# A change to a kernel

A Trainium2 kernel in raw Bass. Each change is traced through the code before it is run; then its result is given, and at the end why.

## The kernel

This version passes the check below. Parts that the changes do not touch are left out, as marked.

~~~python
from contextlib import ExitStack
import concourse.bass as bass
from concourse import mybir
ALU = mybir.AluOpType
ACT = mybir.ActivationFunctionType
AX = mybir.AxisListType
F32 = mybir.dt.float32
F32R = mybir.dt.float32r
I32 = mybir.dt.int32
P = 128
HEADS = 8
EPS = 1e-5
MASKED = -1000000.0
LOWEST = -3.0e38
RSQRT_MAGIC = 0x5F3759DF
NEWTON = 3
NEWTON_OPS = 4
def block(nc, x, cond, mask, ln_w, ln_b, Wq, bq, Wk, bk, Wv, bv, W_emb, b_emb, ln2_w, ln2_b, W_out, b_out, out):
    B, S, D = x.shape
    TE = cond.shape[1]
    T = S // P
    C = D // P
    DH = D // HEADS
    HC = P // DH
    KE = TE // P
    ME = 2 * D // P
# ... lines 27 to 30 left out
    with ExitStack() as ctx:
        def sb(name, shape, dt=F32):
            return ctx.enter_context(nc.sbuf_tensor(name, shape, dt))
        def sem(name):
            return ctx.enter_context(nc.semaphore(name))
        bank = [ctx.enter_context(nc.psum_tensor(f"bank{n}", [P, 512], F32)) for n in range(8)]
        K_BANKS = [0, 1]
        QV_BANKS = [2, 3, 4, 5]
        KT_BANKS = [0, 1]
        YT_BANKS = [6, 7]
        QT_BANKS = [2, 3]
        ATT_BANK = 0
        XT_BANKS = [4, 5]
        O_BANKS = [0, 1]
        Y_BANKS = [1, 2, 3, 6]
        LAST_O_BANKS = [2, 3, 4, 5]
        COLS_BANK, COND_T_BANK, BIAS_COL_BANK, BIAS_ROW_BANK = 0, 1, 7, 6
        EMB_BANK = 7
        ident = sb("ident", [P, P])
        head_block = sb("head_block", [P, HC, DH])
        ones = sb("ones", [P, P], F32R)
        wk_raw = sb("wk_raw", [P, C, D])
        wk_hi, wk_lo = sb("wk_hi", [P, C, D], F32R), sb("wk_lo", [P, C, D], F32R)
        wqv_raw = sb("wqv_raw", [P, C, 2 * D])
        wqv_hi, wqv_lo = sb("wqv_hi", [P, C, 2 * D], F32R), sb("wqv_lo", [P, C, 2 * D], F32R)
        wo_raw = sb("wo_raw", [P, C, D])
        wo_hi, wo_lo = sb("wo_hi", [P, C, D], F32R), sb("wo_lo", [P, C, D], F32R)
        vectors = [("ln_w", ln_w, C), ("ln_b", ln_b, C), ("bk", bk, C), ("ln2_w", ln2_w, C), ("ln2_b", ln2_b, C),
                   ("b_emb", b_emb, ME)]
        VR = sum(rows for _, _, rows in vectors)
        vec_rows, vec_cols = sb("vec_rows", [VR, P]), sb("vec_cols", [P, VR])
        col, at = {}, 0
        for name, _, rows in vectors:
            col[name] = vec_cols[:, at:at + rows]
            at += rows
        ln_w_col, ln_b_col, bk_in, ln2_w_col, ln2_b_col, b_emb_col = (
            col[name] for name in ("ln_w", "ln_b", "bk", "ln2_w", "ln2_b", "b_emb"))
        bk_col = sb("bk_col", [P, C])
        bqv_in = sb("bqv_in", [1, 2 * D])
        bqv_row = sb("bqv_row", [1, 2 * D])
        bqv_parts = sb("bqv_parts", [P, 2 * D], F32R)
        bo_all = sb("bo_all", [P, D])
        w_emb = sb("w_emb", [P, KE, 2 * D])
        cond_sb, cond_tanh, cond_silu2 = sb("cond_sb", [B, TE]), sb("cond_tanh", [B, TE]), sb("cond_silu2", [B, TE])
        cond_T = sb("cond_T", [P, KE, B])
        emb_T = sb("emb_T", [P, ME, B])
        half_gain, half_shift = sb("half_gain", [P, C, B]), sb("half_shift", [P, C, B])
        mod_scale, mod_shift = sb("mod_scale", [P, C, B]), sb("mod_shift", [P, C, B])
# ... lines 79 to 81 left out
        stats1, mv1, var1, rstd1, newt1 = (sb("stats1", [P, T, 6]), sb("mv1", [P, T, 2]), sb("var1", [P, T]),
                                           sb("rstd1", [P, T]), sb("newt1", [P, T]))
# ... lines 84 to 100 left out
        h_hi, h_lo = sb("h_hi", [P, C, S], F32R), sb("h_lo", [P, C, S], F32R)
        last_h_hi, last_h_lo = sb("last_h_hi", [P, C, S], F32R), sb("last_h_lo", [P, C, S], F32R)
        x_in, half_x_in, mask_in, stored = sem("x_in"), sem("half_x_in"), sem("mask_in"), sem("stored")
        cond_in, wk_in, wqv_in, wo_in, rows_in, bias_rows_in, emb_in, maskcol_in, bo_in = (
            sem("cond_in"), sem("wk_in"), sem("wqv_in"), sem("wo_in"), sem("rows_in"), sem("bias_rows_in"), sem("emb_in"),
            sem("maskcol_in"), sem("bo_in"))
        ident_zero, ident_ready, consts_ready = sem("ident_zero"), sem("ident_ready"), sem("consts_ready")
        cols_mm, cols_ready = sem("cols_mm"), sem("cols_ready")
        w_hi_ready, w_lo_ready, newton_step = sem("w_hi_ready"), sem("w_lo_ready"), sem("newton_step")
        bias_col_mm, bias_row_mm, bias_step, bias_ready = (
            sem("bias_col_mm"), sem("bias_row_mm"), sem("bias_step"), sem("bias_ready"))
        cond_tanh_ready, cond_silu_ready, cond_T_mm, cond_T_ready, emb_mm, emb_step, mod_ready = (
            sem("cond_tanh_ready"), sem("cond_silu_ready"), sem("cond_T_mm"), sem("cond_T_ready"), sem("emb_mm"),
            sem("emb_step"), sem("mod_ready"))
        xT_mm, k_mm, qv_mm, kT_mm, qT_mm, att_mm, y_mm, yT_mm, o_mm = (
            sem("xT_mm"), sem("k_mm"), sem("qv_mm"), sem("kT_mm"), sem("qT_mm"), sem("att_mm"), sem("y_mm"),
# ... lines 117 to 127 left out
        mask_ready, newton1_step, rstd1_ready, newton2_step, rstd2_ready, yhat_ready, h_lo_ready, x_biased = (
            sem("mask_ready"), sem("newton1_step"), sem("rstd1_ready"), sem("newton2_step"), sem("rstd2_ready"),
            sem("yhat_ready"), sem("h_lo_ready"), sem("x_biased"))
# ... lines 131 to 133 left out
        def await_then(eng, semaphore, value):
            eng.wait_ge(semaphore, value)
            eng.sem_inc(passed, 1)
        @program.sync
        def _(sp):
            def load_x(n):
                sp.dma_start(x_all[:, bass.ds(n, 1)].rearrange("p a t d -> p (a t d)"),
                             x_rows[bass.ds(n, 1)].rearrange("a p n -> (a p) n")).then_inc(x_in, 16)
            def load_mask(n):
                sp.dma_start(mask_raw[:], mask_rows[bass.ds(n, 1)].broadcast_to([P, S])).then_inc(mask_in, 16)
            def store(n):
                sp.wait_ge(out_ready, n * C + C)
                sp.dma_start(out_rows[bass.ds(n, 1)].rearrange("a p n -> (a p) n"),
                             x_all[:, bass.ds(n, 1)].rearrange("p a t d -> p (a t d)")).then_inc(stored, 16)
            half = T // 2
            for b, arrived in enumerate((half_x_in, x_in)):
                sp.dma_start(x_all[:, 0, b * half:(b + 1) * half, :].rearrange("p t d -> p (t d)"),
                             x_rows[0][:, b * half * D:(b + 1) * half * D]).then_inc(arrived, 16)
            row = 0
            for _, vector, rows in vectors:
                sp.dma_start(vec_rows[row:row + rows, :], vector.rearrange("(c p) -> c p", p=P)).then_inc(rows_in, 16)
                row += rows
            sp.dma_start(wk_raw[:], Wk.rearrange("(c p) n -> p c n", p=P)).then_inc(wk_in, 16)
            sp.dma_start(wqv_raw[:, :, 0:D], Wq.rearrange("(c p) n -> p c n", p=P)).then_inc(wqv_in, 16)
            sp.dma_start(wqv_raw[:, :, D:2 * D], Wv.rearrange("(c p) n -> p c n", p=P)).then_inc(wqv_in, 16)
            sp.dma_start(bqv_in[:, 0:D], bq.rearrange("(a d) -> a d", a=1)).then_inc(bias_rows_in, 16)
            sp.dma_start(bqv_in[:, D:2 * D], bv.rearrange("(a d) -> a d", a=1)).then_inc(bias_rows_in, 16)
            load_mask(0)
            sp.dma_start(mask_col[:], mask.rearrange("b (p t) o -> p b (t o)", t=T)).then_inc(maskcol_in, 16)
            sp.dma_start(bo_all[:], b_out.rearrange("(a d) -> a d", a=1).broadcast_to([P, D])).then_inc(bo_in, 16)
            sp.wait_ge(x_in, 16)
            load_x(1)
            sp.dma_start(w_emb[:], W_emb.rearrange("(k p) n -> p k n", p=P)).then_inc(emb_in, 16)
            sp.dma_start(wo_raw[:], W_out.rearrange("(c p) n -> p c n", p=P)).then_inc(wo_in, 16)
            sp.wait_ge(mask_ready, 1)
            load_mask(1)
            with sp.Fori(2, B) as n:
                sp.wait_ge(x_in, n * 16)
                load_x(n)
            sp.wait_ge(mask_ready, 2)
            load_mask(2)
            with sp.Fori(3, B) as n:
                sp.wait_ge(mask_ready, n)
                load_mask(n)
                store(n - 3)
            for n in range(B - 3, B - 1):
                store(n)
            for b in range(2):
                sp.wait_ge(out_ready, C * (B - 1) + b + 1)
                tiles = slice(b * T // 2, (b + 1) * T // 2)
                sp.dma_start(out_rows[B - 1][:, tiles.start * D:tiles.stop * D],
                             x_all[:, B - 1, tiles].rearrange("p t d -> p (t d)")).then_inc(stored, 16)
            sp.wait_ge(stored, 16 * (B + 1))
        @program.tensor
        def _(pe):
            def split_product(out_ap, stationary, moving, last=None, before=None):
                for c in range(C):
                    if before is not None:
                        before(c)
                    s_hi, s_lo = stationary(c)
                    m_hi, m_lo = moving(c)
                    nc.tensor.matmul(out_ap, lhsT=s_hi, rhs=m_hi, start=c == 0, stop=False)
                    nc.tensor.matmul(out_ap, lhsT=s_hi, rhs=m_lo, start=False, stop=False)
                    ins = nc.tensor.matmul(out_ap, lhsT=s_lo, rhs=m_hi, start=False, stop=c == C - 1 and last is None)
                if last is not None:
                    if before is not None:
                        before(C)
                    ins = nc.tensor.matmul(out_ap, lhsT=last[0], rhs=last[1], start=False, stop=True)
                return ins
            def tokens(t):
                return slice(t * P, (t + 1) * P)
            def channels(c):
                return slice(c * P, (c + 1) * P)
            def first_transpose_x():
                for t in range(T):
                    pe.wait_ge(xhat_ready, t + 1)
                    for c in range(C):
                        ins = nc.tensor.transpose(bank[XT_BANKS[c]][:, tokens(t)], xhat[:, t, channels(c)], ident[:])
                        if t == T - 1:
                            ins.then_inc(xT_mm, 1)
            def transpose_x(n):
                pe.wait_ge(xhat_ready, n * T + T)
                for c in range(C):
                    for t in range(T):
                        ins = nc.tensor.transpose(bank[XT_BANKS[c]][:, tokens(t)], xhat[:, t, channels(c)], ident[:])
                    ins.then_inc(xT_mm, 1)
            def project_k(n):
                pe.wait_ge(xT_lo_ready, n * C + C)
                for m in range(C):
                    if m == 1:
                        pe.wait_ge(y_ready, n * T - T + 1)
                    split_product(bank[K_BANKS[m]][:, :],
                                  lambda c: (wk_hi[:, c, channels(m)], wk_lo[:, c, channels(m)]),
                                  lambda c: (xT_hi[:, c, :], xT_lo[:, c, :])).then_inc(k_mm, 1)
            def first_project_k_hi():
                for m in range(C):
                    for c in range(C):
                        if m == 0:
                            pe.wait_ge(xT_hi_ready, c + 1)
                        for w in (wk_hi, wk_lo):
                            nc.tensor.matmul(bank[K_BANKS[m]][:, :], lhsT=w[:, c, channels(m)], rhs=xT_hi[:, c, :],
                                             start=c == 0 and w is wk_hi, stop=False)
            def first_project_k_lo():
                pe.wait_ge(xT_lo_ready, C)
                for m in range(C):
                    for c in range(C):
                        ins = nc.tensor.matmul(bank[K_BANKS[m]][:, :], lhsT=wk_hi[:, c, channels(m)],
                                               rhs=xT_lo[:, c, :], start=False, stop=c == C - 1)
                    ins.then_inc(k_mm, 1)
            def project_qv(n, t, first):
                def await_bias(c):
                    if c == C:
                        pe.wait_ge(bias_ready, 1)
                if not first and t < 2:
                    pe.wait_ge(y_ready, n * T - T + t + 2)
                split_product(bank[QV_BANKS[t]][:, :],
                              lambda c: (xT_hi[:, c, tokens(t)], xT_lo[:, c, tokens(t)]),
                              lambda c: (wqv_hi[:, c, :], wqv_lo[:, c, :]),
                              last=(ones[:], bqv_parts[:]), before=await_bias if first and t == 0 else None).then_inc(qv_mm, 1)
            def transpose_k(n, out):
                if out:
                    pe.wait_ge(out_ready, n * C - C)
                pe.wait_ge(k_exp_ready, n * C + C)
                for t in range(T):
# ... lines 258 to 260 left out
                    if t % 2 == 1:
                        ins.then_inc(kT_mm, 1)
            def transpose_y(n, first=False):
                if first:
                    pe.wait_ge(emb_step, 1)
                pe.wait_ge(yhat_ready, n * T + T)
                for c in range(C):
# ... lines 268 to 277 left out
            def attend_k_v(n):
# ... lines 279 to 285 left out
                ins.then_inc(att_mm, 1)
            def attend_q(n, first):
                pe.wait_ge(qT_ready, n * C + C)
                for t in range(T):
# ... lines 290 to 297 left out
            def project_out_half(b):
                for t in (2 * b, 2 * b + 1):
                    ins = split_product(bank[O_BANKS[b]][:, (t % 2) * D:(t % 2 + 1) * D],
                                        lambda c: (h_hi[:, c, tokens(t)], h_lo[:, c, tokens(t)]),
                                        lambda c: (wo_hi[:, c, :], wo_lo[:, c, :]))
                ins.then_inc(o_mm, 1)
            def project_out(n):
                pe.wait_ge(h_lo_ready, n * C + C)
                pe.wait_ge(k_masked, n * C + 3 * C)
                for b in range(2):
                    project_out_half(b)
# ... lines 309 to 329 left out
            def bias_columns():
                pe.wait_ge(wk_in, 16)
                for m in range(C):
                    for c in range(C):
                        ins = nc.tensor.matmul(bank[BIAS_COL_BANK][:, m:m + 1], lhsT=wk_raw[:, c, channels(m)],
                                               rhs=ln_b_col[:, c:c + 1], start=c == 0, stop=c == C - 1)
                ins.then_inc(bias_col_mm, 1)
            def bias_row():
                pe.wait_ge(wqv_in, 32)
                for c in range(C):
                    ins = nc.tensor.matmul(bank[BIAS_ROW_BANK][0:1, :], lhsT=ln_b_col[:, c:c + 1],
                                           rhs=wqv_raw[:, c, :], start=c == 0, stop=c == C - 1)
                ins.then_inc(bias_row_mm, 1)
            def transpose_cond():
                pe.wait_ge(cond_silu_ready, 1)
                for k in range(KE):
                    ins = nc.tensor.transpose(bank[COND_T_BANK][:, k * B:(k + 1) * B], cond_silu2[:, k * P:(k + 1) * P],
                                              ident[0:B, 0:B])
                ins.then_inc(cond_T_mm, 1)
            def embed(m):
                pe.wait_ge(emb_in, 16)
                for k in range(KE):
                    ins = nc.tensor.matmul(bank[EMB_BANK][:, m * B:(m + 1) * B], lhsT=w_emb[:, k, m * P:(m + 1) * P],
                                           rhs=cond_T[:, k, :], start=k == 0, stop=k == KE - 1)
                ins.then_inc(emb_mm, 1)
            def step(i, number=2, last=False):
                first, second = number == 0, number == 1
                for t in range(T):
                    if t == 2 and number >= 2:
                        project_out(i - 2)
                    project_qv(i, t, first)
                    if second:
                        embed(t)
                transpose_k(i, number >= 2)
                if not first:
                    transpose_y(i - 1, second)
                transpose_q(i)
                attend_k_v(i)
                if not last:
                    transpose_x(i + 1)
                attend_q(i, first)
                if not last:
                    project_k(i + 1)
            pe.wait_ge(ident_ready, 1)
            pe.wait_ge(rows_in, 16 * len(vectors))
            nc.tensor.transpose(bank[COLS_BANK][:, 0:VR], vec_rows[:], ident[0:VR, 0:VR]).then_inc(cols_mm, 1)
            pe.wait_ge(cols_ready, 1)
            transpose_cond()
            first_transpose_x()
            pe.wait_ge(w_lo_ready, 1)
            pe.wait_ge(cond_T_ready, 1)
            first_project_k_hi()
            bias_row()
            bias_columns()
            first_project_k_lo()
            pe.wait_ge(w_lo_ready, 2)
            step(0, number=0)
            step(1, number=1)
# ... lines 388 to 396 left out
        def _(dve):
            def average(n, stats, mv, step_sem):
                await_then(dve, step_sem, n * 4 + 1)
                for t in range(T):
                    ins = nc.vector.bn_aggr(mv[:, t, :], stats[:, t, :])
                ins.then_inc(step_sem, 1)
            def add_eps(n, mv, var, step_sem):
                dve.wait_ge(step_sem, n * 4 + 2)
                nc.vector.tensor_scalar(var[:], mv[:, :, 1], EPS, None, ALU.add).then_inc(step_sem, 1)
            def halve_bits(n, var, bits, step_sem):
                dve.wait_ge(step_sem, n * 4 + 3)
                nc.vector.tensor_scalar(bits[:], var[:].bitcast(I32), 1, None, ALU.logical_shift_right).then_inc(step_sem, 1)
            def guess(n, bits, rstd, step_sem, seed_sem):
                dve.wait_ge(step_sem, n * 4 + 4)
                nc.vector.tensor_scalar(rstd[:].bitcast(I32), bits[:], -1.0, float(RSQRT_MAGIC), ALU.mult,
                                        ALU.add).then_inc(seed_sem, 1)
            def newton_stages(count, var, rstd, work, ready):
                def square():
                    nc.vector.tensor_tensor(work[:], rstd[:], rstd[:], ALU.mult).then_inc(newton_step, 1)
                def half_product():
                    nc.vector.scalar_tensor_tensor(out=work[:], in0=work[:], scalar=-0.5, in1=var[:], op0=ALU.mult,
                                                   op1=ALU.mult).then_inc(newton_step, 1)
                def correct():
                    return nc.vector.scalar_tensor_tensor(out=rstd[:], in0=work[:], scalar=1.5, in1=rstd[:], op0=ALU.add,
                                                          op1=ALU.mult)
                def stage(s, at):
                    if at or s:
                        dve.wait_ge(newton_step, count + 3 * s + at)
                    (square, half_product)[at]()
                def corrected(s):
                    dve.wait_ge(newton_step, count + 3 * s + 2)
                    correct().then_inc(newton_step if s < NEWTON - 1 else ready, 1)
                return [stage_of for s in range(NEWTON) for stage_of in
                        (lambda s=s: stage(s, 0), lambda s=s: stage(s, 1), lambda s=s: corrected(s))]
            def x_statistics(n, halves=False):
                if halves:
                    dve.wait_ge(half_x_in, 16)
                else:
                    dve.wait_ge(x_in, n * 16 + 16)
                for t in range(T):
                    if halves and t == T // 2:
                        dve.wait_ge(x_in, 16)
                    ins = nc.vector.bn_stats(stats1[:, t, :], x_all[:, bass.ds(n, 1), t, :].rearrange("p a d -> p (a d)"))
                ins.then_inc(ln1_step, 1)
            def x_stages(n):
                return [lambda: average(n, stats1, mv1, ln1_step), lambda: add_eps(n, mv1, var1, ln1_step),
                        lambda: halve_bits(n, var1, bits1, ln1_step), lambda: guess(n, bits1, rstd1, ln1_step, seed1)]
            def y_stages(n):
                return [lambda: average(n, stats2, mv2, ln2_step), lambda: add_eps(n, mv2, var2, ln2_step),
                        lambda: halve_bits(n, var2, bits2, ln2_step), lambda: guess(n, bits2, rstd2, ln2_step, seed2)]
            def normalise_x(n):
                dve.wait_ge(rstd1_ready, n + 1)
                for t in range(T):
                    nc.vector.tensor_scalar(xhat[:, t, :], x_all[:, bass.ds(n, 1), t, :].rearrange("p a d -> p (a d)"),
                                            mv1[:, t, 0:1], rstd1[:, t:t + 1], ALU.subtract, ALU.mult).then_inc(xhat_ready, 1)
            def rest_of_xT(n):
                for c in range(C):
                    dve.wait_ge(xT_hi_ready, n * C + c + 1)
                    nc.vector.tensor_tensor(xT_lo[:, c, :], bank[XT_BANKS[c]][:, :], xT_hi[:, c, :].bitcast(F32),
                                            ALU.subtract).then_inc(xT_lo_ready, 1)
            def mask_k(n, c):
                dve.wait_ge(mask_ready, n + 1)
                await_then(dve, k_mm, n * C + c + 1)
                nc.vector.tensor_tensor_reduce(k_exp[:, c, :], bank[K_BANKS[c]][:, :],
                                               mask_add[:].rearrange("p t s -> p (t s)"), 1.0, LOWEST,
                                               ALU.add, ALU.max, k_max[:, c:c + 1]).then_inc(k_masked, 1)
            def shift_k(n):
                dve.wait_ge(k_masked, n * C + C)
                nc.vector.tensor_tensor(k_shift[:], k_max[:], bk_col[:], ALU.add).then_inc(k_step, 1)
            def bias_k(n):
                dve.wait_ge(k_step, n + 1)
                nc.vector.tensor_tensor(k_bias[:], bk_col[:], k_shift[:], ALU.subtract).then_inc(k_bias_ready, 1)
            def shift_q(n, t):
                q = bank[QV_BANKS[t]][:, 0:D].rearrange("p (h d) -> p h d", h=HEADS)
                dve.wait_ge(qv_mm, n * T + t + 1)
                nc.vector.tensor_reduce(q_max[:, t, :], q, AX.X, ALU.max).then_inc(q_max_ready, 1)
                dve.wait_ge(q_max_ready, n * T + t + 1)
                nc.vector.tensor_tensor(q_exp[:, t, :].rearrange("p (h d) -> p h d", h=HEADS), q,
                                        q_max[:, t, :].unsqueeze(2).to_broadcast([P, HEADS, DH]),
                                        ALU.subtract).then_inc(q_shifted, 1)
            def copy_k(n):
                dve.wait_ge(kT_mm, n * 2 + 1)
                nc.vector.tensor_copy(k_sb[:, 0:2, :].rearrange("p t d -> p (t d)"), bank[KT_BANKS[0]][:, :]).then_inc(k_low_ready, 1)
            def invert_k_sum(n):
                dve.wait_ge(k_exp_ready, n * C + C)
                nc.vector.reciprocal(k_rsum[:], k_sum[:]).then_inc(rsum_ready, 1)
# ... lines 483 to 489 left out
            def y_parts(t):
                return bank[Y_BANKS[t]][:, 0:C * (P + HC)].rearrange("p (c n) -> p c n", c=C)
            def invert_q_sums(n, t):
                dve.wait_ge(y_mm, n * T + t + 1)
                nc.vector.reciprocal(q_rsum[:, t, :].rearrange("p (c h) -> p c h", c=C),
                                     y_parts(t)[:, :, P:P + HC]).then_inc(y_rsum_ready, 1)
# ... lines 496 to 501 left out
            def y_statistics(n, t):
                dve.wait_ge(y_ready, n * T + t + 1)
                ins = nc.vector.bn_stats(stats2[:, t, :], y_sb[:, t, :])
                if t == T - 1:
                    ins.then_inc(ln2_step, 1)
# ... lines 507 to 521 left out
            def last_yhat(n):
                dve.wait_ge(rstd2_ready, n + 1)
                for t in range(T):
                    nc.vector.tensor_scalar(y_sb[:, t, :], y_sb[:, t, :], mv2[:, t, 0:1], rstd2[:, t:t + 1],
                                            ALU.subtract, ALU.mult).then_inc(yhat_ready, 1)
            def last_z(n, c):
                dve.wait_ge(yT_mm, n * C + c + 1)
                nc.vector.tensor_scalar(h_full[:, c, :], bank[YT_BANKS[c]][:, :], mod_scale[:, c, n:n + 1],
                                        mod_shift[:, c, n:n + 1], ALU.mult, ALU.add).then_inc(z_ready, 1)
            def last_rest_of_h(n, c):
                dve.wait_ge(h_hi_ready, n * C + c + 1)
                nc.vector.tensor_tensor(last_h_lo[:, c, :], h_full[:, c, :], last_h_hi[:, c, :].bitcast(F32),
                                        ALU.subtract).then_inc(last_h_lo_ready, 1)
            def last_add_out(n, t):
                dve.wait_ge(o_mm, n * 2 + t + 1)
                ins = nc.vector.tensor_tensor(x_all[:, n, t, :], bank[LAST_O_BANKS[t]][:, 0:D], x_all[:, n, t, :], ALU.add)
                if t % 2:
                    ins.then_inc(out_ready, 1)
            def copy_qT(n):
                for c in range(C):
                    dve.wait_ge(qT_mm, n * C + c + 1)
                    nc.vector.tensor_copy(qT[:, c, :], bank[QT_BANKS[c]][:, :]).then_inc(qT_ready, 1)
            def gate_h(n, c):
                dve.wait_ge(tanh_ready, n * C + c + 1)
                nc.vector.scalar_tensor_tensor(out=h_full[:, c, :], in0=h_tanh[:, c, :], scalar=1.0, in1=h_full[:, c, :],
                                               op0=ALU.add, op1=ALU.mult).then_inc(h_ready, 1)
            def add_out(n, b):
                dve.wait_ge(x_biased, n + 1)
                dve.wait_ge(o_mm, n * 2 + b + 1)
                rows = x_all[:, bass.ds(n, 1), 2 * b:2 * b + 2, :].rearrange("p a t d -> p (a t d)")
                nc.vector.tensor_tensor(rows, bank[O_BANKS[b]][:, :], rows, ALU.add).then_inc(out_ready, 1)
            def rest_of_scaled(lo, raw, hi, order):
                dve.wait_ge(w_hi_ready, order)
                for c in range(C):
                    ins = nc.vector.scalar_tensor_tensor(out=lo[:, c, :], in0=raw[:, c, :], scalar=ln_w_col[:, c:c + 1],
                                                         in1=hi[:, c, :].bitcast(F32), op0=ALU.mult, op1=ALU.subtract)
                ins.then_inc(w_lo_ready, 1)
            def rest_of_wo():
                dve.wait_ge(w_hi_ready, 3)
                nc.vector.tensor_tensor(wo_lo[:], wo_raw[:], wo_hi[:].bitcast(F32), ALU.subtract).then_inc(w_lo_ready, 1)
            def copy_cols():
                dve.wait_ge(cols_mm, 1)
                nc.vector.tensor_copy(vec_cols[:], bank[COLS_BANK][:, 0:VR]).then_inc(cols_ready, 1)
            def key_bias():
                dve.wait_ge(bias_col_mm, 1)
                nc.vector.tensor_tensor(bk_col[:], bank[BIAS_COL_BANK][:, 0:C], bk_in[:], ALU.add).then_inc(bias_ready, 1)
            def query_value_bias():
                dve.wait_ge(bias_row_mm, 1)
                dve.wait_ge(bias_rows_in, 32)
                dve.wait_ge(consts_ready, 1)
                nc.vector.tensor_tensor(bqv_row[:], bank[BIAS_ROW_BANK][0:1, :], bqv_in[:], ALU.add).then_inc(bias_step, 1)
                dve.wait_ge(bias_step, 1)
                nc.vector.tensor_copy(bqv_parts[0:1, :], bqv_row[:]).then_inc(bias_step, 1)
                dve.wait_ge(bias_step, 2)
                nc.vector.tensor_tensor(bqv_parts[32:33, :], bqv_row[:], bqv_parts[0:1, :].bitcast(F32),
                                        ALU.subtract).then_inc(bias_ready, 1)
            def silu_cond():
                dve.wait_ge(cond_tanh_ready, 1)
                nc.vector.scalar_tensor_tensor(out=cond_silu2[:], in0=cond_tanh[:], scalar=1.0, in1=cond_sb[:],
                                               op0=ALU.add, op1=ALU.mult).then_inc(cond_silu_ready, 1)
            def copy_cond_T():
                dve.wait_ge(cond_T_mm, 1)
                nc.vector.tensor_copy(cond_T[:].rearrange("p k b -> p (k b)"), bank[COND_T_BANK][:, 0:KE * B]).then_inc(cond_T_ready, 1)
            def modulation():
                dve.wait_ge(emb_mm, ME)
                for m in range(ME):
                    ins = nc.vector.tensor_scalar(emb_T[:, m, :], bank[EMB_BANK][:, m * B:(m + 1) * B], 0.5, b_emb_col[:, m:m + 1],
                                                  ALU.mult, ALU.add)
                ins.then_inc(emb_step, 1)
                dve.wait_ge(emb_step, 1)
                nc.vector.tensor_scalar(half_gain[:], emb_T[:, 0:C, :], 1.0, 0.5, ALU.add, ALU.mult)
                nc.vector.tensor_scalar(half_shift[:], emb_T[:, C:2 * C, :], 0.5, None, ALU.mult).then_inc(emb_step, 1)
                dve.wait_ge(emb_step, 2)
                for c in range(C):
                    nc.vector.tensor_scalar(mod_scale[:, c, :], half_gain[:, c, :], ln2_w_col[:, c:c + 1], None, ALU.mult)
                    ins = nc.vector.scalar_tensor_tensor(out=mod_shift[:, c, :], in0=half_gain[:, c, :], scalar=ln2_b_col[:, c:c + 1],
                                                         in1=half_shift[:, c, :], op0=ALU.mult, op1=ALU.add)
                ins.then_inc(mod_ready, 1)
            def step(i, number=2, stats=True):
                first, second = number == 0, number == 1
                x_stage, y_stage = x_stages(i + 2), y_stages(i)
                shift_q(i, 0)
                shift_q(i, 1)
                normalise_x(i + 1)
                if number >= 2:
                    add_out(i - 2, 0)
                    add_out(i - 2, 1)
                shift_q(i, 2)
                shift_q(i, 3)
                if second:
                    modulation()
                copy_k(i)
                invert_k_sum(i)
                if stats:
                    x_statistics(i + 2)
                    x_stage[0]()
                if not first:
                    gate_h(i - 1, 0)
                if stats:
                    x_stage[1]()
                normalise_att(i)
                if stats:
                    x_stage[2]()
                rest_of_xT(i + 1)
                if stats:
                    x_stage[3]()
                normalise_y(i)
                if not first:
                    gate_h(i - 1, 1)
                for t in range(T):
                    y_statistics(i, t)
                mask_k(i + 1, 0)
                y_stage[0]()
                mask_k(i + 1, 1)
                y_stage[1]()
                shift_k(i + 1)
                y_stage[2]()
                bias_k(i + 1)
                y_stage[3]()
# ... lines 641 to 671 left out
            x_statistics(0, halves=True)
            for stage in x_stages(0):
                stage()
            silu_cond()
            dve.wait_ge(seed1, 1)
            newton_x = newton_stages(0, var1, rstd1, newt1, rstd1_ready)
            for stage in newton_x[:3]:
                stage()
            copy_cols()
            for stage in newton_x[3:]:
                stage()
            copy_cond_T()
            normalise_x(0)
            rest_of_scaled(wk_lo, wk_raw, wk_hi, 1)
            rest_of_xT(0)
            rest_of_scaled(wqv_lo, wqv_raw, wqv_hi, 2)
            x_statistics(1)
            for stage in x_stages(1):
                stage()
            query_value_bias()
            key_bias()
            for c in range(C):
                mask_k(0, c)
            shift_k(0)
# ... lines 696 to 704 left out
        def _(act):
            def split_hi_x(n):
                for c in range(C):
                    act.wait_ge(xT_mm, n * C + c + 1)
                    nc.scalar.activation(xT_hi[:, c, :], bank[XT_BANKS[c]][:, :], ACT.Copy).then_inc(xT_hi_ready, 1)
            def exp_k(n):
                act.wait_ge(k_bias_ready, n + 1)
                for c in range(C):
                    nc.scalar.activation(k_exp[:, c, :], k_exp[:, c, :], ACT.Exp, bias=k_bias[:, c:c + 1],
                                         accum_out=k_sum[:, c:c + 1]).then_inc(k_exp_ready, 1)
            def exp_q_and_mask_v(n, t):
                act.wait_ge(q_shifted, n * T + t + 1)
                nc.scalar.activation(q_exp[:, t, :], q_exp[:, t, :], ACT.Exp).then_inc(q_exp_ready, 1)
                nc.scalar.activation(v_sb[:, t, :], bank[QV_BANKS[t]][:, D:2 * D], ACT.Copy,
                                     scale=mask_col[:, bass.ds(n, 1), t:t + 1].rearrange("p a t -> p (a t)")).then_inc(v_ready, 1)
            def normalise_y(n):
                act.wait_ge(y_bias_ready, n + 1)
                for t in range(T):
                    nc.scalar.activation(y_sb[:, t, :], y_sb[:, t, :], ACT.Identity, scale=rstd2[:, t:t + 1],
                                         bias=y_bias[:, t:t + 1]).then_inc(yhat_ready, 1)
            def copy_k(n):
                act.wait_ge(kT_mm, n * 2 + 2)
                nc.scalar.activation(k_sb[:, 2:4, :].rearrange("p t d -> p (t d)"), bank[KT_BANKS[1]][:, :],
                                     ACT.Copy).then_inc(k_high_ready, 1)
            def copy_qT(n):
                for c in range(C):
                    act.wait_ge(qT_mm, n * C + c + 1)
                    nc.scalar.activation(qT[:, c, :], bank[QT_BANKS[c]][:, :], ACT.Copy).then_inc(qT_ready, 1)
            def modulate(n, c):
# ... lines 734 to 738 left out
            def split_hi_h(n, h_hi=h_hi):
                for c in range(C):
                    act.wait_ge(h_ready, n * C + c + 1)
                    nc.scalar.activation(h_hi[:, c, :], h_full[:, c, :], ACT.Copy).then_inc(h_hi_ready, 1)
            def step(i, first=False, second=False):
                exp_q_and_mask_v(i, 0)
                exp_q_and_mask_v(i, 1)
                if not first:
                    normalise_y(i - 1)
                exp_q_and_mask_v(i, 2)
                exp_q_and_mask_v(i, 3)
                copy_k(i)
                if second:
                    act.wait_ge(mod_ready, 1)
                if not first:
                    modulate(i - 1, 0)
                copy_qT(i)
                split_hi_x(i + 1)
                if not first:
                    modulate(i - 1, 1)
                    split_hi_h(i - 1)
                exp_k(i + 1)
            def last_step(i):
# ... lines 762 to 770 left out
                for c in range(C):
                    act.wait_ge(yT_mm, i * C + c + 1)
                    if c == 1:
                        act.wait_ge(z_ready, 1)
                    nc.scalar.activation(h_tanh[:, c, :], bank[YT_BANKS[c]][:, :], ACT.Tanh, scale=mod_scale[:, c, i:i + 1],
                                         bias=mod_shift[:, c, i:i + 1]).then_inc(tanh_ready, 1)
                split_hi_h(i, last_h_hi)
            act.dma_start(cond_sb[:], cond).then_inc(cond_in, 16)
            act.wait_ge(cond_in, 16)
            nc.scalar.activation(cond_tanh[:], cond_sb[:], ACT.Tanh, scale=0.5).then_inc(cond_tanh_ready, 1)
            act.wait_ge(cols_ready, 1)
            for arrived, raw, hi in ((16, wk_raw, wk_hi), (32, wqv_raw, wqv_hi)):
                act.wait_ge(wk_in if raw is wk_raw else wqv_in, arrived)
                for c in range(C):
                    ins = nc.scalar.activation(hi[:, c, :], raw[:, c, :], ACT.Copy, scale=ln_w_col[:, c:c + 1])
                ins.then_inc(w_hi_ready, 1)
            split_hi_x(0)
            act.wait_ge(wo_in, 16)
            nc.scalar.activation(wo_hi[:], wo_raw[:], ACT.Copy).then_inc(w_hi_ready, 1)
            act.wait_ge(maskcol_in, 16)
            exp_k(0)
            step(0, first=True)
# ... lines 793 to 797 left out
        def _(pool):
# ... lines 799 to 804 left out
            def newton(n, var, rstd, work, seed_sem, step_sem, ready_sem):
# ... lines 806 to 808 left out
                for s in range(NEWTON):
                    at = s * NEWTON_OPS
                    if s:
                        pool.wait_ge(step_sem, done * steps + at)
                    nc.gpsimd.tensor_tensor(work[:], rstd[:], rstd[:], ALU.mult).then_inc(step_sem, 1)
                    pool.wait_ge(step_sem, done * steps + at + 1)
                    nc.gpsimd.tensor_tensor(work[:], work[:], var[:], ALU.mult).then_inc(step_sem, 1)
                    await_then(pool, step_sem, done * steps + at + 2)
                    nc.gpsimd.tensor_scalar(work[:], work[:], -0.5, 1.5, ALU.mult, ALU.add).then_inc(step_sem, 1)
                    pool.wait_ge(step_sem, done * steps + at + 3)
                    ins = nc.gpsimd.tensor_tensor(rstd[:], rstd[:], work[:], ALU.mult)
                    ins.then_inc(step_sem if s < NEWTON - 1 else ready_sem, 1)
            def newton_x(n):
                newton(n, var1, rstd1, newt1, seed1, newton1_step, rstd1_ready)
            def newton_y(n):
# ... lines 824 to 828 left out
            def bias_x(n):
                pool.wait_ge(xhat_ready, n * T + T)
                rows = x_all[:, bass.ds(n, 1), :, :].rearrange("p a t d -> p (a t) d")
                nc.gpsimd.tensor_tensor(rows, rows, bo_all[:].unsqueeze(1).to_broadcast([P, T, D]), ALU.add).then_inc(x_biased, 1)
            def rest_of_h(n, h_hi=h_hi, h_lo=h_lo, chunks=C):
                for c in range(chunks):
                    pool.wait_ge(h_hi_ready, n * C + c + 1)
                    nc.gpsimd.tensor_tensor(h_lo[:, c, :], h_full[:, c, :], h_hi[:, c, :].bitcast(F32),
                                            ALU.subtract).then_inc(h_lo_ready, 1)
            def step(i, first=False, stats=True):
                prepare_mask(i + 1)
                bias_x(i + 1)
                if stats:
                    newton_x(i + 2)
                if not first:
                    rest_of_h(i - 1)
                newton_y(i)
# ... lines 846 to 869 left out
_INS = ["x", "cond_2048", "mask_BxSx1_fk1", "L0_cond_ln_w", "L0_cond_ln_b", "L0_cond_Wq", "L0_cond_bq", "L0_cond_Wk",
        "L0_cond_bk", "L0_cond_Wv", "L0_cond_bv", "L0_cond_W_emb", "L0_cond_b_emb", "L0_cond_ln2_w", "L0_cond_ln2_b",
        "L0_cond_W_out", "L0_cond_b_out"]
def kernel(**inputs):
# ... lines 874 to 878 left out
    for name in _INS:
        a = np.ascontiguousarray(inputs[name])
        arrays[f"in_{name}"] = a
        args.append(nc.dram_tensor(f"in_{name}", a.shape, mybir.dt.from_np(a.dtype), kind="ExternalInput").ap())
    shape = np.asarray(inputs["x"]).shape
    out = nc.dram_tensor("out", shape, F32, kind="ExternalOutput").ap()
# ... lines 885 to 888 left out
~~~

## The check

Each version is built for the chip and then run in the instruction-level simulator with its race detector on. The run must end, and the outputs must be finite and agree with the reference within bounds. A version can fail by a data race, a semaphore race, a deadlock, NaN or inf, wrong values, a read of memory that it has not written, or a refusal by the build. The simulator fills memory that was never written with NaN and refuses most reads of bytes that still belong to an earlier tile. The race detector takes semaphore waits and drains, with what follows from them, as order. Queue order serves between TensorE's matmuls and transposes, except in the row-tile case below; on another engine it does not order a compute instruction's write after an earlier compute instruction's read, whatever the distance. It also counts as data races, when nothing orders them, two engines on one PSUM bank and 32-partition quadrant, reads included; two matmuls from different row tiles of one tiling mode into one bank and quadrant; and two Pool instructions in which different Q7 cores both read or both write the same 16 partitions, the cores being counted from each operand's start partition. A wait on an engine's compute instruction covers its earlier compute instructions. Most reads of SBUF or PSUM bytes last written under another tensor's name are refused, padding included.

## Change 1, to the kernel above

~~~diff
--- before.py
+++ after.py
@@ -44,7 +44,7 @@
         O_BANKS = [0, 1]
         Y_BANKS = [1, 2, 3, 6]
         LAST_O_BANKS = [2, 3, 4, 5]
-        COLS_BANK, COND_T_BANK, BIAS_COL_BANK, BIAS_ROW_BANK = 0, 1, 7, 6
+        COLS_BANK, LATE_COLS_BANK, BIAS_COL_BANK, BIAS_ROW_BANK = 0, 3, 7, 6
         EMB_BANK = 7
         ident = sb("ident", [P, P])
         head_block = sb("head_block", [P, HC, DH])
@@ -55,16 +55,19 @@
         wqv_hi, wqv_lo = sb("wqv_hi", [P, C, 2 * D], F32R), sb("wqv_lo", [P, C, 2 * D], F32R)
         wo_raw = sb("wo_raw", [P, C, D])
         wo_hi, wo_lo = sb("wo_hi", [P, C, D], F32R), sb("wo_lo", [P, C, D], F32R)
-        vectors = [("ln_w", ln_w, C), ("ln_b", ln_b, C), ("bk", bk, C), ("ln2_w", ln2_w, C), ("ln2_b", ln2_b, C),
-                   ("b_emb", b_emb, ME)]
-        VR = sum(rows for _, _, rows in vectors)
-        vec_rows, vec_cols = sb("vec_rows", [VR, P]), sb("vec_cols", [P, VR])
-        col, at = {}, 0
-        for name, _, rows in vectors:
-            col[name] = vec_cols[:, at:at + rows]
-            at += rows
+        early_vectors = [("ln_w", ln_w, C), ("ln_b", ln_b, C), ("bk", bk, C)]
+        late_vectors = [("ln2_w", ln2_w, C), ("ln2_b", ln2_b, C), ("b_emb", b_emb, ME)]
+        EARLY, LATE = (sum(rows for _, _, rows in v) for v in (early_vectors, late_vectors))
+        early_rows, early_cols = sb("early_rows", [EARLY, P]), sb("early_cols", [P, EARLY])
+        late_rows, late_cols = sb("late_rows", [LATE, P]), sb("late_cols", [P, KE * B + LATE])
+        col = {}
+        for vectors, cols, at in ((early_vectors, early_cols, 0), (late_vectors, late_cols, KE * B)):
+            for name, _, rows in vectors:
+                col[name] = cols[:, at:at + rows]
+                at += rows
         ln_w_col, ln_b_col, bk_in, ln2_w_col, ln2_b_col, b_emb_col = (
             col[name] for name in ("ln_w", "ln_b", "bk", "ln2_w", "ln2_b", "b_emb"))
+        cond_T = late_cols[:, 0:KE * B].rearrange("p (k b) -> p k b", k=KE)
         bk_col = sb("bk_col", [P, C])
         bqv_in = sb("bqv_in", [1, 2 * D])
         bqv_row = sb("bqv_row", [1, 2 * D])
@@ -72,7 +75,6 @@
         bo_all = sb("bo_all", [P, D])
         w_emb = sb("w_emb", [P, KE, 2 * D])
         cond_sb, cond_tanh, cond_silu2 = sb("cond_sb", [B, TE]), sb("cond_tanh", [B, TE]), sb("cond_silu2", [B, TE])
-        cond_T = sb("cond_T", [P, KE, B])
         emb_T = sb("emb_T", [P, ME, B])
         half_gain, half_shift = sb("half_gain", [P, C, B]), sb("half_shift", [P, C, B])
         mod_scale, mod_shift = sb("mod_scale", [P, C, B]), sb("mod_shift", [P, C, B])
@@ -101,16 +103,16 @@
         h_hi, h_lo = sb("h_hi", [P, C, S], F32R), sb("h_lo", [P, C, S], F32R)
         last_h_hi, last_h_lo = sb("last_h_hi", [P, C, S], F32R), sb("last_h_lo", [P, C, S], F32R)
         x_in, half_x_in, mask_in, stored = sem("x_in"), sem("half_x_in"), sem("mask_in"), sem("stored")
-        cond_in, wk_in, wqv_in, wo_in, rows_in, bias_rows_in, emb_in, maskcol_in, bo_in = (
-            sem("cond_in"), sem("wk_in"), sem("wqv_in"), sem("wo_in"), sem("rows_in"), sem("bias_rows_in"), sem("emb_in"),
+        cond_in, wk_in, wqv_in, wo_in, early_in, late_in, bias_rows_in, emb_in, maskcol_in, bo_in = (
+            sem("cond_in"), sem("wk_in"), sem("wqv_in"), sem("wo_in"), sem("early_in"), sem("late_in"), sem("bias_rows_in"), sem("emb_in"),
             sem("maskcol_in"), sem("bo_in"))
         ident_zero, ident_ready, consts_ready = sem("ident_zero"), sem("ident_ready"), sem("consts_ready")
         cols_mm, cols_ready = sem("cols_mm"), sem("cols_ready")
         w_hi_ready, w_lo_ready, newton_step = sem("w_hi_ready"), sem("w_lo_ready"), sem("newton_step")
         bias_col_mm, bias_row_mm, bias_step, bias_ready = (
             sem("bias_col_mm"), sem("bias_row_mm"), sem("bias_step"), sem("bias_ready"))
-        cond_tanh_ready, cond_silu_ready, cond_T_mm, cond_T_ready, emb_mm, emb_step, mod_ready = (
-            sem("cond_tanh_ready"), sem("cond_silu_ready"), sem("cond_T_mm"), sem("cond_T_ready"), sem("emb_mm"),
+        cond_tanh_ready, cond_silu_ready, late_cols_mm, late_cols_ready, emb_mm, emb_step, mod_ready = (
+            sem("cond_tanh_ready"), sem("cond_silu_ready"), sem("late_cols_mm"), sem("late_cols_ready"), sem("emb_mm"),
             sem("emb_step"), sem("mod_ready"))
         xT_mm, k_mm, qv_mm, kT_mm, qT_mm, att_mm, y_mm, yT_mm, o_mm = (
             sem("xT_mm"), sem("k_mm"), sem("qv_mm"), sem("kT_mm"), sem("qT_mm"), sem("att_mm"), sem("y_mm"),
@@ -145,19 +147,23 @@
                 sp.wait_ge(out_ready, n * C + C)
                 sp.dma_start(out_rows[bass.ds(n, 1)].rearrange("a p n -> (a p) n"),
                              x_all[:, bass.ds(n, 1)].rearrange("p a t d -> p (a t d)")).then_inc(stored, 16)
+            def load_vectors(vectors, row_tile, arrived):
+                row = 0
+                for _, vector, rows in vectors:
+                    sp.dma_start(row_tile[row:row + rows, :], vector.rearrange("(c p) -> c p", p=P)).then_inc(arrived, 16)
+                    row += rows
             half = T // 2
             for b, arrived in enumerate((half_x_in, x_in)):
                 sp.dma_start(x_all[:, 0, b * half:(b + 1) * half, :].rearrange("p t d -> p (t d)"),
                              x_rows[0][:, b * half * D:(b + 1) * half * D]).then_inc(arrived, 16)
-            row = 0
-            for _, vector, rows in vectors:
-                sp.dma_start(vec_rows[row:row + rows, :], vector.rearrange("(c p) -> c p", p=P)).then_inc(rows_in, 16)
-                row += rows
+            load_vectors(early_vectors, early_rows, early_in)
             sp.dma_start(wk_raw[:], Wk.rearrange("(c p) n -> p c n", p=P)).then_inc(wk_in, 16)
             sp.dma_start(wqv_raw[:, :, 0:D], Wq.rearrange("(c p) n -> p c n", p=P)).then_inc(wqv_in, 16)
             sp.dma_start(wqv_raw[:, :, D:2 * D], Wv.rearrange("(c p) n -> p c n", p=P)).then_inc(wqv_in, 16)
             sp.dma_start(bqv_in[:, 0:D], bq.rearrange("(a d) -> a d", a=1)).then_inc(bias_rows_in, 16)
             sp.dma_start(bqv_in[:, D:2 * D], bv.rearrange("(a d) -> a d", a=1)).then_inc(bias_rows_in, 16)
+            sp.dma_start(cond_sb[:], cond).then_inc(cond_in, 16)
+            load_vectors(late_vectors, late_rows, late_in)
             load_mask(0)
             sp.dma_start(mask_col[:], mask.rearrange("b (p t) o -> p b (t o)", t=T)).then_inc(maskcol_in, 16)
             sp.dma_start(bo_all[:], b_out.rearrange("(a d) -> a d", a=1).broadcast_to([P, D])).then_inc(bo_in, 16)
@@ -244,6 +250,8 @@
                 def await_bias(c):
                     if c == C:
                         pe.wait_ge(bias_ready, 1)
+                if first and t == 1:
+                    pe.wait_ge(late_cols_ready, 1)
                 if not first and t < 2:
                     pe.wait_ge(y_ready, n * T - T + t + 2)
                 split_product(bank[QV_BANKS[t]][:, :],
@@ -335,17 +343,20 @@
                                                rhs=ln_b_col[:, c:c + 1], start=c == 0, stop=c == C - 1)
                 ins.then_inc(bias_col_mm, 1)
             def bias_row():
-                pe.wait_ge(wqv_in, 32)
-                for c in range(C):
-                    ins = nc.tensor.matmul(bank[BIAS_ROW_BANK][0:1, :], lhsT=ln_b_col[:, c:c + 1],
-                                           rhs=wqv_raw[:, c, :], start=c == 0, stop=c == C - 1)
+                for b in range(2):
+                    pe.wait_ge(wqv_in, 16 * b + 16)
+                    half = slice(b * D, (b + 1) * D)
+                    for c in range(C):
+                        ins = nc.tensor.matmul(bank[BIAS_ROW_BANK][0:1, half], lhsT=ln_b_col[:, c:c + 1],
+                                               rhs=wqv_raw[:, c, half], start=c == 0, stop=c == C - 1)
                 ins.then_inc(bias_row_mm, 1)
-            def transpose_cond():
+            def transpose_late():
                 pe.wait_ge(cond_silu_ready, 1)
+                pe.wait_ge(late_in, 16 * len(late_vectors))
                 for k in range(KE):
-                    ins = nc.tensor.transpose(bank[COND_T_BANK][:, k * B:(k + 1) * B], cond_silu2[:, k * P:(k + 1) * P],
-                                              ident[0:B, 0:B])
-                ins.then_inc(cond_T_mm, 1)
+                    nc.tensor.transpose(bank[LATE_COLS_BANK][:, k * B:(k + 1) * B], cond_silu2[:, k * P:(k + 1) * P], ident[0:B, 0:B])
+                nc.tensor.transpose(bank[LATE_COLS_BANK][:, KE * B:KE * B + LATE], late_rows[:],
+                                    ident[0:LATE, 0:LATE]).then_inc(late_cols_mm, 1)
             def embed(m):
                 pe.wait_ge(emb_in, 16)
                 for k in range(KE):
@@ -371,16 +382,15 @@
                 if not last:
                     project_k(i + 1)
             pe.wait_ge(ident_ready, 1)
-            pe.wait_ge(rows_in, 16 * len(vectors))
-            nc.tensor.transpose(bank[COLS_BANK][:, 0:VR], vec_rows[:], ident[0:VR, 0:VR]).then_inc(cols_mm, 1)
+            pe.wait_ge(early_in, 16 * len(early_vectors))
+            nc.tensor.transpose(bank[COLS_BANK][:, 0:EARLY], early_rows[:], ident[0:EARLY, 0:EARLY]).then_inc(cols_mm, 1)
             pe.wait_ge(cols_ready, 1)
-            transpose_cond()
+            bias_row()
             first_transpose_x()
             pe.wait_ge(w_lo_ready, 1)
-            pe.wait_ge(cond_T_ready, 1)
             first_project_k_hi()
-            bias_row()
             bias_columns()
+            transpose_late()
             first_project_k_lo()
             pe.wait_ge(w_lo_ready, 2)
             step(0, number=0)
@@ -561,7 +571,7 @@
                 nc.vector.tensor_tensor(wo_lo[:], wo_raw[:], wo_hi[:].bitcast(F32), ALU.subtract).then_inc(w_lo_ready, 1)
             def copy_cols():
                 dve.wait_ge(cols_mm, 1)
-                nc.vector.tensor_copy(vec_cols[:], bank[COLS_BANK][:, 0:VR]).then_inc(cols_ready, 1)
+                nc.vector.tensor_copy(early_cols[:], bank[COLS_BANK][:, 0:EARLY]).then_inc(cols_ready, 1)
             def key_bias():
                 dve.wait_ge(bias_col_mm, 1)
                 nc.vector.tensor_tensor(bk_col[:], bank[BIAS_COL_BANK][:, 0:C], bk_in[:], ALU.add).then_inc(bias_ready, 1)
@@ -579,9 +589,9 @@
                 dve.wait_ge(cond_tanh_ready, 1)
                 nc.vector.scalar_tensor_tensor(out=cond_silu2[:], in0=cond_tanh[:], scalar=1.0, in1=cond_sb[:],
                                                op0=ALU.add, op1=ALU.mult).then_inc(cond_silu_ready, 1)
-            def copy_cond_T():
-                dve.wait_ge(cond_T_mm, 1)
-                nc.vector.tensor_copy(cond_T[:].rearrange("p k b -> p (k b)"), bank[COND_T_BANK][:, 0:KE * B]).then_inc(cond_T_ready, 1)
+            def copy_late_cols():
+                dve.wait_ge(late_cols_mm, 1)
+                nc.vector.tensor_copy(late_cols[:], bank[LATE_COLS_BANK][:, 0:KE * B + LATE]).then_inc(late_cols_ready, 1)
             def modulation():
                 dve.wait_ge(emb_mm, ME)
                 for m in range(ME):
@@ -672,24 +682,21 @@
             x_statistics(0, halves=True)
             for stage in x_stages(0):
                 stage()
-            silu_cond()
+            copy_cols()
             dve.wait_ge(seed1, 1)
-            newton_x = newton_stages(0, var1, rstd1, newt1, rstd1_ready)
-            for stage in newton_x[:3]:
+            for stage in newton_stages(0, var1, rstd1, newt1, rstd1_ready):
                 stage()
-            copy_cols()
-            for stage in newton_x[3:]:
-                stage()
-            copy_cond_T()
             normalise_x(0)
             rest_of_scaled(wk_lo, wk_raw, wk_hi, 1)
+            query_value_bias()
+            silu_cond()
             rest_of_xT(0)
             rest_of_scaled(wqv_lo, wqv_raw, wqv_hi, 2)
+            copy_late_cols()
+            key_bias()
             x_statistics(1)
             for stage in x_stages(1):
                 stage()
-            query_value_bias()
-            key_bias()
             for c in range(C):
                 mask_k(0, c)
             shift_k(0)
@@ -775,15 +782,14 @@
                     nc.scalar.activation(h_tanh[:, c, :], bank[YT_BANKS[c]][:, :], ACT.Tanh, scale=mod_scale[:, c, i:i + 1],
                                          bias=mod_shift[:, c, i:i + 1]).then_inc(tanh_ready, 1)
                 split_hi_h(i, last_h_hi)
-            act.dma_start(cond_sb[:], cond).then_inc(cond_in, 16)
-            act.wait_ge(cond_in, 16)
-            nc.scalar.activation(cond_tanh[:], cond_sb[:], ACT.Tanh, scale=0.5).then_inc(cond_tanh_ready, 1)
             act.wait_ge(cols_ready, 1)
             for arrived, raw, hi in ((16, wk_raw, wk_hi), (32, wqv_raw, wqv_hi)):
                 act.wait_ge(wk_in if raw is wk_raw else wqv_in, arrived)
                 for c in range(C):
                     ins = nc.scalar.activation(hi[:, c, :], raw[:, c, :], ACT.Copy, scale=ln_w_col[:, c:c + 1])
                 ins.then_inc(w_hi_ready, 1)
+            act.wait_ge(cond_in, 16)
+            nc.scalar.activation(cond_tanh[:], cond_sb[:], ACT.Tanh, scale=0.5).then_inc(cond_tanh_ready, 1)
             split_hi_x(0)
             act.wait_ge(wo_in, 16)
             nc.scalar.activation(wo_hi[:], wo_raw[:], ACT.Copy).then_inc(w_hi_ready, 1)
~~~

### Trace

1. Hunks in diff order.
- Bank constants: `COND_T_BANK` 1 becomes `LATE_COLS_BANK` 3.
- Vectors split into early (ln_w, ln_b, bk) and late (ln2_w, ln2_b, b_emb), with tiles `early_rows`, `early_cols`, `late_rows`, `late_cols`; `cond_T` becomes a view of `late_cols`.
- Semaphores: `rows_in` becomes `early_in` and `late_in`; `cond_T_mm`/`cond_T_ready` become `late_cols_mm`/`late_cols_ready`.
- SP: `load_vectors` is called twice; the `cond_sb` load moves here from ACT.
- PE: `project_qv` gains a wait on `late_cols_ready`; `bias_row` runs in two halves; `transpose_late` replaces `transpose_cond`; the prologue is reordered.
- DVE: `copy_cols` shrinks, `copy_late_cols` is new, the prologue is reordered.
- ACT: the tanh of cond moves after the weight splits.

2. Sizes. A bank of 512 columns is filled by `x` transposes over S and by 2·D, so D = 256, C = 2, S = 512, T = 4, ME = 4. TE = 512, so KE = 4. EARLY = 6 and LATE = 8. The late bank holds 4·B + 8 columns, which needs B of at most 126. B is not printed. `x_all` alone takes 4 KiB·B per partition; with weights (24 KiB), `w_emb` (8 KiB) and the three cond tiles (6 KiB), B = 32 would already need 166 KiB, and the other tiles take more than what is left. B is therefore below 32, and the bank holds it.

3. Row tiles in bank 3. Could the B-row and 8-row transposes be different row tiles? Both operands start at partition 0, and both have fewer than 32 rows. They share row group 0, so TensorE queue order serves.

4. Who writes `late_cols` before its readers? `copy_late_cols` writes the whole tile, 4·B + 8 columns, all written by the 4 + 1 transposes. `embed` on PE runs in step 1, after `if first and t == 1: pe.wait_ge(late_cols_ready, 1)` in step 0. `modulation` reads `b_emb_col` after `emb_mm` reaches ME, which follows that PE wait. Closed on both engines.

5. Bank 3 reuse. DVE reads it in `copy_late_cols`; the next printed PE writer is `project_qv` at t = 1, `QV_BANKS[1]` = 3, behind the same wait. That line closes the bank conflict.

6. Bank 6 reuse. `bias_row` writes it earlier, DVE reads it in `query_value_bias`, and PE waits `bias_ready` at 1 in step 0 before later use. `query_value_bias` still precedes `key_bias` on DVE, so the count of 1 still means the row bias. Bank 0: `first_project_k_hi` follows `cols_ready`, so `copy_cols` has finished reading.

7. Deadlock? PE: columns, `bias_row`, x transposes, w_lo 1, k hi, bias columns, late transposes, k lo. `transpose_late` needs `silu_cond`, which needs the ACT tanh, which needs only the weight loads, `cols_ready` and cond. On DVE `silu_cond` follows `query_value_bias`, needing `bias_row_mm`, issued by PE much earlier. `first_project_k_hi` needs `xT_hi` from ACT, after the tanh; none of that waits for a later PE instruction. `copy_late_cols` waits for `transpose_late`, which waits for no later DVE line. No cycle appears.

8. Moved reads of `early_cols`. `rest_of_scaled` on DVE waits `w_hi_ready`, which ACT raises after `cols_ready`, so the column copy is complete. `cond_sb` is read by ACT after `cond_in` 16 and by DVE after `cond_tanh_ready`.

9. The halved `bias_row`. SP issues `sp.dma_start(wqv_raw[:, :, 0:D], ...).then_inc(wqv_in, 16)` and then `sp.dma_start(wqv_raw[:, :, D:2 * D], ...).then_inc(wqv_in, 16)` with no wait between. For b = 0 PE runs `pe.wait_ge(wqv_in, 16 * b + 16)`, a wait for 16, then reads `wqv_raw[:, c, 0:256]`. Can a count of 16 arise without the first load being done? The Trainium skill (DMA: Bandwidth & Descriptors) says each participating engine posts its own +1, that completion is not FIFO per issuing engine, and that two in-flight DMAs sharing one semaphore let a wait for the first's count pass through the second's early completions. For example, 10 increments of the Wq load plus 6 of the Wv load make 16 while six engines' share of Wq is outstanding.

10. Is there another line ordering the two? Nothing on SP stands between them, and PE's earlier waits are `ident_ready`, `early_in` and `cols_ready`, none tied to the Wq load. For b = 1 the wait is 32, which only both full loads meet; that one is sound. The earlier code waited only for 32, as ACT's `(32, wqv_raw, wqv_hi)` still does.

11. Does any printed wait before the change rest on a partial count of two loads in flight? `x_in` uses `half_x_in` for the first half and `sp.wait_ge(x_in, 16)` before `load_x(1)`; `load_mask(1)` follows `mask_ready`; `bias_rows_in` is waited for at 32 and `rows_in` at its total. Each wait there covers every increment outstanding, so the new 16 is a different case.

12. Two halves in bank 6: disjoint columns, each with its own `start`. The second `start` clears written-bits after the first half's group has finished, so its data stands.

13. Forecast. The remaining new accesses close. The wait at 16 on `wqv_in` can be met by increments of either of two unordered DMAs; that holds on every schedule, as a property of the semaphore's use. The consequent unordered read of `wqv_raw` would be a data race, but the ambiguous wait is met first. A semaphore race is expected.

Verdict before the run: it fails with a semaphore race (chance of passing: 6 in 100).

### Result

The version failed with a semaphore race.

~~~text
SemaphoreRace: PE (I-145) waits for semaphore $106 wqv_in >= 16, which can be met by SP (I-58) (incremented it to 16) and also by SP (I-59) (incremented it to 32): on hardware the wait may pass after either.
~~~

## Trying a fix

Step 9 found it: PE's I-145 is the b = 0 wait for 16 on `wqv_in`; SP's I-58 is the Wq load, I-59 the Wv load. Each load needs its own semaphore, so PE keeps its halves and ACT waits for both.

~~~diff
--- before.py
+++ after.py
@@ -104,6 +104,6 @@
         last_h_hi, last_h_lo = sb("last_h_hi", [P, C, S], F32R), sb("last_h_lo", [P, C, S], F32R)
         x_in, half_x_in, mask_in, stored = sem("x_in"), sem("half_x_in"), sem("mask_in"), sem("stored")
-        cond_in, wk_in, wqv_in, wo_in, early_in, late_in, bias_rows_in, emb_in, maskcol_in, bo_in = (
-            sem("cond_in"), sem("wk_in"), sem("wqv_in"), sem("wo_in"), sem("early_in"), sem("late_in"), sem("bias_rows_in"), sem("emb_in"),
+        cond_in, wk_in, wq_in, wv_in, wo_in, early_in, late_in, bias_rows_in, emb_in, maskcol_in, bo_in = (
+            sem("cond_in"), sem("wk_in"), sem("wq_in"), sem("wv_in"), sem("wo_in"), sem("early_in"), sem("late_in"), sem("bias_rows_in"), sem("emb_in"),
             sem("maskcol_in"), sem("bo_in"))
         ident_zero, ident_ready, consts_ready = sem("ident_zero"), sem("ident_ready"), sem("consts_ready")
@@ -159,6 +159,6 @@
             load_vectors(early_vectors, early_rows, early_in)
             sp.dma_start(wk_raw[:], Wk.rearrange("(c p) n -> p c n", p=P)).then_inc(wk_in, 16)
-            sp.dma_start(wqv_raw[:, :, 0:D], Wq.rearrange("(c p) n -> p c n", p=P)).then_inc(wqv_in, 16)
-            sp.dma_start(wqv_raw[:, :, D:2 * D], Wv.rearrange("(c p) n -> p c n", p=P)).then_inc(wqv_in, 16)
+            sp.dma_start(wqv_raw[:, :, 0:D], Wq.rearrange("(c p) n -> p c n", p=P)).then_inc(wq_in, 16)
+            sp.dma_start(wqv_raw[:, :, D:2 * D], Wv.rearrange("(c p) n -> p c n", p=P)).then_inc(wv_in, 16)
             sp.dma_start(bqv_in[:, 0:D], bq.rearrange("(a d) -> a d", a=1)).then_inc(bias_rows_in, 16)
             sp.dma_start(bqv_in[:, D:2 * D], bv.rearrange("(a d) -> a d", a=1)).then_inc(bias_rows_in, 16)
@@ -344,6 +344,6 @@
                 ins.then_inc(bias_col_mm, 1)
             def bias_row():
-                for b in range(2):
-                    pe.wait_ge(wqv_in, 16 * b + 16)
+                for b, arrived in enumerate((wq_in, wv_in)):
+                    pe.wait_ge(arrived, 16)
                     half = slice(b * D, (b + 1) * D)
                     for c in range(C):
@@ -784,6 +784,7 @@
                 split_hi_h(i, last_h_hi)
             act.wait_ge(cols_ready, 1)
-            for arrived, raw, hi in ((16, wk_raw, wk_hi), (32, wqv_raw, wqv_hi)):
-                act.wait_ge(wk_in if raw is wk_raw else wqv_in, arrived)
+            for loads, raw, hi in (((wk_in,), wk_raw, wk_hi), ((wq_in, wv_in), wqv_raw, wqv_hi)):
+                for arrived in loads:
+                    act.wait_ge(arrived, 16)
                 for c in range(C):
                     ins = nc.scalar.activation(hi[:, c, :], raw[:, c, :], ACT.Copy, scale=ln_w_col[:, c:c + 1])
~~~

Each wait for 16 now counts one load's full increment, so neither load can satisfy the other's wait. PE reads only the arrived half, and ACT reads `wqv_raw` after both loads. One more semaphore is needed, likely within the limit. A left-out use of `wqv_in` would fail the build but is unlikely. A second fault in the reordered prologue could have been hidden, though its printed waits close. A pass is expected. Chance of passing: 88 in 100.

The patched version passed the check.

The run confirms the repair in the simulator; the patched version was not run on a chip. It cures the fault: each load has its own semaphore, and PE's early start on the Wq half stays, so nothing of the change is given up beyond one more semaphore. The renaming rested on left-out lines not using `wqv_in`, and the passing build bears that out. The PE and ACT hunks were tested only together.

## Why change 1 failed

The rule is the one in step 9, from the Trainium skill's DMA page: where loads that share a semaphore are not ordered, only a count that needs the increments of all of them shows that a given load has landed. Before the change, `bias_row` and ACT both waited for 32, which only both full loads reach.

A chip would be harmed too: the matmuls could read parts of `wqv_raw[:, c, 0:D]` that have not landed.

The trace in hindsight. Steps 9 and 10 decided the case and hold: step 9 asked whether 16 can arise without the first load, and step 10 closed the escape through PE's earlier waits. Step 11's contrast holds for the waits that it names. DVE's waits on `x_in` can leave a later load's increments uncounted, and they are safe because SP issues that load only after the counted increments have arrived. Step 2 bounds B by space, since it is not printed; step 3's "fewer than 32 rows" inherits that bound. The failing run settles only the wait at 16. The patched version keeps the rest of the change and passed.

To carry over. When a change waits for part of the count of a semaphore that several DMAs in flight share, check whether another DMA's increments can supply that part. They cannot when they are ordered after the wait or after the increments that it counts, for instance because the later load is issued only once the earlier count has arrived. Without such an order, wait for the full total or give each load its own semaphore.
